# A change to a kernel

A Trainium2 kernel in raw Bass. Each change is traced through the code before it is run; then its result is given, and at the end why.

## The kernel

This version passes the check below. Parts that the changes do not touch are left out, as marked.

~~~python
from contextlib import ExitStack
import concourse.bass as bass
from concourse import mybir
ALU = mybir.AluOpType
# ... lines 5 to 10 stand in the diff
CAP = 64
LN_EPS = 1e-5
# ... lines 13 to 15 left out
CHUNK = 32
NONE = -32768.0
def macaron_kernel(nc, x, w_qkv, b_qkv, w_out, b_out, gate_wT, gate_b, w1T, w2T, w3T, ws1T, ws2T, ws3T, out):
    B, L, D = x.shape
    T = B * L
    NI = T // P
    NE = gate_wT.shape[1]
    I = w1T.shape[2]
    NS = NE * CAP // P
    E = D // HEADS
    VW = HEADS * (E + 1)
    HV = VW // 2
    NQ = L // P
# ... lines 29 to 34 stand in the diff
    with ctx:
        def sb(name, shape, dt=F32):
            return ctx.enter_context(nc.sbuf_tensor(name, shape, dt))
        def sem(name):
            return ctx.enter_context(nc.semaphore(name))
        rows_d = nc.dram_tensor("rows_d", (T, D), F32, kind="Internal").ap()
        planes_d = [nc.dram_tensor(f"planes{f}_d", (4 * T, D), F32, kind="Internal").ap() for f in range(2)]
        attn_d = nc.dram_tensor("attn_d", (T, D), F32, kind="Internal").ap()
        X = sb("X", [P, NI, D])
        A = sb("A", [P, NI, D])
        XT = sb("XT", [P, T])
        Bb = sb("Bb", [P, NE * RW])
        Cb = sb("Cb", [P, 2 * NI * (NE + 2)])
        Eb = sb("Eb", [P, NE * NI])
        w1s = sb("w1s", [P, NE, I])
        w3s = sb("w3s", [P, NE, I])
        w2s = sb("w2s", [I, NE, D])
        ring = sb("ring", [P, 2 * (P + I + I + P)])
        ident = sb("ident", [P, P])
        before = sb("before", [P, P])
        causal = sb("causal", [P, CHUNK])
# ... lines 56 to 62 stand in the diff
        plane0 = sb("plane0", [P, 1])
        gate_s = sb("gate_s", [P, NE])
        gateb = sb("gateb", [P, NE])
        ws1s = sb("ws1s", [P, 2 * I])
        ws3s = sb("ws3s", [P, 2 * I])
        ws2s = sb("ws2s", [I, 2, D])
# ... lines 69 to 73 left out
        st = sb("st", [P, 8, NI])
        top8 = sb("top8", [P, NI, 8])
        st2 = sb("st2", [P, 6, NE])
        sl = sb("sl", [P, 3, NS])
        tok_i = sb("tok_i", [P, NS], I32)
# ... lines 79 to 99 stand in the diff
        o += 2 * I
# ... lines 101 to 106 stand in the diff
        o = NQ * NC * VW
        HTB, KT, QT0 = (Bb[:, o + k * L:o + (k + 1) * L] for k in range(3))
        SW = Cb[:, 0:NQ * NC * VW].rearrange("p (q c v) -> p q c v", q=NQ, c=NC)
# ... lines 110 to 115 left out
        spare = w3s[:, :, :].rearrange("p e i -> p (e i)")
        QT1, EK, RK = (spare[:, k * L:(k + 1) * L] for k in range(3))
        QT = (QT0, QT1)
# ... lines 119 to 135 stand in the diff
        xT_sb = sem("xT_sb")
        rows_out = sem("rows_out")
        logits_ps = sem("logits_ps")
        shifted = sem("shifted")
        exp_done = sem("exp_done")
        totals = sem("totals")
        base_ps = sem("base_ps")
        table_ready = sem("table_ready")
        look_ps = sem("look_ps")
        slots_ready = sem("slots_ready")
        gathered = [sem(f"gathered{k}") for k in range(8)]
        xbT_ps = sem("xbT_ps")
        xbT_sb = sem("xbT_sb")
# ... lines 149 to 151 left out
        gT_ps = sem("gT_ps")
        gT_sb = sem("gT_sb")
        y_ps = sem("y_ps")
# ... lines 155 to 166 stand in the diff
        qT_ps = sem("qT_ps")
        kT_ps = sem("kT_ps")
# ... lines 169 to 193 left out
        oo_stored = sem("oo_stored")
        attn_in = sem("attn_in")
# ... lines 196 to 207 stand in the diff
            sp.dma_start(ws3s[:, :], ws3T).then_inc(small_in, 16)
            sp.dma_start(ws2s[:, :, :], ws2T).then_inc(small_in, 16)
            sp.dma_start(wqkv[:, :], w_qkv).then_inc(small_in, 16)
            sp.dma_start(wout[:, :], w_out).then_inc(small_in, 16)
            sp.dma_start(bq[:, 0:1], b_qkv[0:D].rearrange("(p a) -> p a", a=1)).then_inc(small_in, 16)
            sp.dma_start(bq[:, 1:2], b_qkv[D:2 * D].rearrange("(p a) -> p a", a=1)).then_inc(small_in, 16)
            sp.dma_start(bq[:, 2:3], b_qkv[0:D].rearrange("(p a) -> p a", a=1)).then_inc(small_in, 16)
            sp.dma_start(bv[:, :], b_qkv[2 * D:3 * D].rearrange("(a e) -> a e", a=1).broadcast_to([P, D])).then_inc(small_in, 16)
            sp.dma_start(bo[:, :], b_out.rearrange("(a e) -> a e", a=1).broadcast_to([P, D])).then_inc(small_in, 16)
            def clear_planes(f):
                for k in range(4):
                    dst = planes_d[f][k * T:(k + 1) * T, :].rearrange("(p a i) d -> p a (i d)", p=P, i=4)
# ... lines 220 to 251 stand in the diff
            made = [0]
            def then(ins):
                made[0] += 1
                ins.then_inc(const_step, 1)
                pool.wait_ge(const_step, made[0])
# ... lines 257 to 259 left out
            def count(t, base, pattern, per_partition):
                then(pool.iota(t, pattern=pattern, base=base, channel_multiplier=per_partition,
                               allow_small_or_imprecise_dtypes=True))
# ... lines 263 to 275 left out
            keep(chm[:, :], ALU.is_ge, 0, [[-CHUNK, NC]], 1, 0.0)
            keep(chm[:, :], ALU.is_ge, CHUNK - 1, [[CHUNK, NC]], -1, 0.0)
            own3 = own[:, :].rearrange("p (g j f) -> p j g f", g=4, j=4)
# ... lines 279 to 294 stand in the diff
                    n = f * (NS // 2) + s // 2
                    if n:
                        pool.wait_ge(added[s % 2], 16 * n)
                    pool.indirect_dma_start(out=planes_d[f], in_=Y[:, s, :], in_offset=None,
                                            out_offset=bass.IndirectOffsetOnAxis(ap=put_i[:, s:s + 1], axis=0),
                                            bounds_check=4 * T - 1, oob_is_err=False,
                                            compute_op=ALU.add).then_inc(added[s % 2], 16)
                LAG = 6
                for s in range(NS + LAG):
                    if s < NS:
# ... lines 305 to 307 left out
                        pool.indirect_dma_start(out=A[:, s, :], out_offset=None, in_=rows_d,
                                                in_offset=bass.IndirectOffsetOnAxis(ap=tok_i[:, s:s + 1], axis=0),
# ... lines 310 to 317 stand in the diff
                        pool.wait_ge(o_ps, PRIMED + b)
                        for c in range(NC):
                            pool.tensor_tensor(out=VX[:, :, :, c, :].rearrange("p q h f -> p (q h) f"),
                                               in0=VN[par].rearrange("p q h f -> p (q h) f"),
                                               in1=chm[:, c:c + 1].unsqueeze(2).broadcast_to([P, NQ * HEADS, E + 1]),
                                               op=ALU.mult).then_inc(vx_ready, 1)
                    with pool.Fori(0, B // 2) as i:
                        block_diagonal(2 * i, 0)
                        block_diagonal(2 * i + 1, 1)
# ... lines 327 to 356 stand in the diff
                        act.wait_ge(gated, f * NS + s - 1)
                    act.activation(SG[s % 2], bank[2 + s % 2][:, 0:I], ACT.Silu)\
                        .then_inc(silu_done, 1)
                def copy_gT(s):
# ... lines 361 to 373 stand in the diff
                    if 1 <= s <= NS:
# ... lines 375 to 386 stand in the diff
            act.sem_inc(kn_sb, PRIMED)
            def slice_h(b):
                act.wait_ge(v_ps, PRIMED + b)
                act.activation(HTB, XT[:, bass.ds(b * L, L)], ACT.Copy).then_inc(hTb_sb, 1)
            def features(b):
                act.wait_ge(qT_ps, b + 1)
                act.wait_ge(q_ready, PRIMED + b)
                act.activation(EQ, bank[0][:, :], ACT.Exp, bias=bq[:, 2:3], scale=QS).then_inc(q_read, 1)
                act.activation(RQ, bank[0][:, :], ACT.Relu, bias=bq[:, 2:3], scale=QS).then_inc(q_read, 1)
                act.wait_ge(kT_ps, b + 1)
                act.wait_ge(k_ready, PRIMED + b)
                act.activation(EK, bank[1][:, :], ACT.Exp, bias=bq[:, 1:2]).then_inc(k_read, 1)
                act.activation(RK, bank[1][:, :], ACT.Relu, bias=bq[:, 1:2]).then_inc(k_read, 1)
            def split_q(b, par):
                act.wait_ge(q_ready, PRIMED + b + 1)
                act.wait_ge(sc_ps, PRIMED + 4 * b)
                for j in range(4):
                    act.activation(Q4[:, j, :], QT[par], ACT.Copy, scale=hm[:, j:j + 1]).then_inc(q4_ready, 1)
            def copy_kn(b):
                act.wait_ge(kn_ps, b + 1)
                act.wait_ge(kv_ps, PRIMED + NQ * b)
                act.activation(KN.rearrange("p q k -> p (q k)"), bank[3][:, :], ACT.Copy).then_inc(kn_sb, 1)
            def copy_anT(b):
                act.wait_ge(anT_ps, PRIMED + b + 1)
                act.wait_ge(pr_ps, PRIMED + b)
                act.activation(AT, bank[3][:, :], ACT.Copy).then_inc(anT_sb, 1)
# ... lines 413 to 435 left out
            ffn(1)
        @block.tensor
# ... lines 438 to 476 stand in the diff
                        pe.wait_ge(gated, f * NS + s - 1)
                    for w, off in ((w1s, 0), (w3s, I)):
                        for k in range(2):
                            ins = pe.matmul(bank[2 + s % 2][CAP * k:CAP * k + CAP, off:off + I], XBT[s % 2][:, CAP * k:CAP * k + CAP],
                                            w[:, 2 * s + k, :], start=True, stop=True)
# ... lines 482 to 517 stand in the diff
                    if 1 <= s <= NS:
                        hidden(s - 1)
                    if 2 <= s <= NS + 1:
# ... lines 521 to 533 stand in the diff
                pe.wait_ge(hTb_sb, b + 1)
                if not (isinstance(b, int) and b == 0):
# ... lines 536 to 539 left out
                pe.matmul(bank[0][:, :], wqkv[:, 0:D], HTB, start=True, stop=True).then_inc(qT_ps, 1)
                pe.matmul(bank[1][:, :], wqkv[:, D:2 * D], HTB, start=True, stop=True).then_inc(kT_ps, 1)
# ... lines 542 to 565 left out
            def step(b, par, first=False, last=False):
# ... lines 567 to 572 left out
                for g in range(4):
                    rows = slice(32 * g, 32 * g + 32)
# ... lines 575 to 610 left out
                for half in range(2):
                    for c in range(NC):
                        for q in range(NQ):
                            t0 = q * P + c * CHUNK
                            dst = bank[4 + half][32 * q:32 * q + 32, c * HV:(c + 1) * HV]
# ... lines 616 to 635 left out
        def _(dve):
            steps = [0]
            def then(ins):
                steps[0] += 1
                ins.then_inc(dve_step, 1)
                dve.wait_ge(dve_step, steps[0])
            def over(v, n):
                return v.unsqueeze(2).broadcast_to([P, v.shape[1], n])
# ... lines 644 to 671 stand in the diff
                dve.tensor_tensor(BI[:, :, 0:NE], scores, gateb[:, :].unsqueeze(1).broadcast_to([P, NI, NE]), ALU.add)
                dve.memset(BI[:, :, NE:NE + 1], -1e30)
# ... lines 674 to 679 left out
                for i in range(NI):
# ... lines 681 to 688 stand in the diff
                dve.tensor_tensor(st2[:, 1, :], CUM[:, :, NI - 1], st2[:, 0, :], ALU.subtract).then_inc(totals, 1)
                dve.wait_ge(base_ps, f + 1)
                then(dve.tensor_copy(st2[:, 2, :], bank[6][:, 0:NE]))
                then(dve.tensor_tensor(st2[:, 3, :], st2[:, 2, :], st2[:, 1, :], ALU.add))
# ... lines 693 to 702 stand in the diff
                    bk = bank[2 + s0 // PER][:, 0:n * RW].rearrange("p (s r) -> p s r", s=n)
                    dve.tensor_scalar(LE[:, s0:s0 + n, :], bk[:, :, 0:NI], c_of_p[:, 0:1], None, ALU.is_le)
# ... lines 705 to 720 left out
                dve.memset(st[:, 0, :], 0.0).then_inc(slots_ready, 1)
                def gate(s):
                    dve.wait_ge(silu_done, f * NS + s + 1)
                    if s >= 2:
                        dve.wait_ge(gT_ps, f * NS + s - 1)
# ... lines 726 to 760 stand in the diff
                then(dve.memset(v, 1.0))
# ... lines 762 to 764 left out
            def feature(b, k, e, r, dst, last_readers):
                dve.wait_ge((q_read, k_read)[k], 2 * (b + 1))
                dve.tensor_scalar(e, e, 1.0, FEAT_EPS, ALU.min, ALU.add).then_inc(phi_step, 1)
                dve.wait_ge(phi_step, 2 * b + k + 1)
                dve.wait_ge(*last_readers)
                dve.tensor_tensor(dst, e, r, ALU.add).then_inc((q_ready, k_ready)[k], 1)
            def value(b, par):
# ... lines 772 to 775 left out
                dve.tensor_tensor(VN[par][:, :, :, 0:E],
                                  bank[2][:, :].rearrange("p (q h f) -> p q h f", q=NQ, h=HEADS),
                                  bv[:, :].rearrange("p (h f) -> p h f", h=HEADS).unsqueeze(1)
                                  .broadcast_to([P, NQ, HEADS, E]), ALU.add).then_inc(v_ready, 1)
# ... lines 780 to 784 left out
            def project_bias(b):
                dve.wait_ge(pr_ps, PRIMED + b + 1)
                dve.wait_ge(oo_stored, PRIMED + b)
                dve.tensor_tensor(OO.rearrange("p (c d) -> p c d", c=NC),
                                  bank[3][:, :].rearrange("p (c d) -> p c d", c=NC),
                                  bo[:, :].unsqueeze(1).broadcast_to([P, NC, D]), ALU.add).then_inc(oo_ready, 1)
            def step(b, par, first=False, last=False):
# ... lines 792 to 802 left out
                for q in range(NQ):
# ... lines 804 to 810 left out
                    if q < NQ - 1:
                        dve.tensor_tensor(SB[:, q + 1, :], SB[:, q, :], SW[:, q, NC - 1, :], ALU.add).then_inc(sb_ready, 1)
                    else:
                        dve.memset(st[:, 0, 0:1], 0.0).then_inc(sb_ready, 1)
# ... lines 815 to 821 left out
                for k in range(2):
# ... lines 823 to 825 left out
                    dve.tensor_scalar(den, ob[:, :, E], DEN_EPS, None, ALU.add).then_inc(o_step, 1)
                    dve.wait_ge(o_step, 4 * b + 2 * k + 1)
                    dve.reciprocal(rec, den).then_inc(o_step, 1)
                    dve.wait_ge(o_step, 4 * b + 2 * k + 2)
                    dve.tensor_tensor(AN[:, :, k * 8 * E:(k + 1) * 8 * E].rearrange("p c (h f) -> p c h f", h=8),
                                      bank[4 + k][:, 0:NC * HV].rearrange("p (c h f) -> p c h f", c=NC, h=8)[:, :, :, 0:E],
                                      rec.rearrange("p (c h) -> p c h", c=NC).unsqueeze(3)
                                      .broadcast_to([P, NC, 8, E]), ALU.mult).then_inc(an_ready, 1)
# ... lines 834 to 837 left out
            with dve.Fori(0, (B - 2) // 2) as i:
                step(2 * i + 1, 1)
# ... lines 840 to 849 stand in the diff
    from concourse import mybir as _mybir
# ... lines 851 to 878 left out
~~~

## The check

Each version is built for the chip and then run in the instruction-level simulator with its race detector on. The run must end, and the outputs must be finite and agree with the reference within bounds. A version can fail by a data race, a semaphore race, a deadlock, NaN or inf, wrong values, a read of memory that it has not written, or a refusal by the build. The simulator fills memory that was never written with NaN and refuses most reads of bytes that still belong to an earlier tile.

## Change 1, to the kernel above

~~~diff
--- before.py
+++ after.py
@@ -5,6 +5,7 @@
 ACT = mybir.ActivationFunctionType
 AX = mybir.AxisListType.X
 F32 = mybir.dt.float32
+BF16 = mybir.dt.bfloat16
 I32 = mybir.dt.int32
 P = 128
 TOPK = 6
@@ -29,6 +30,11 @@
     NC = P // CHUNK
     RW = 2 * NI + 1
     PER = 7
+    NG = 4
+    GI = NI // NG
+    NSH = NI // 4
+    EARLY = 6
+    BASE_AFTER = 4
     QS = float(E) ** -0.5
     STATES = ((0, 2), (6, 7))
     ctx = ExitStack()
@@ -56,7 +62,6 @@
         own = sb("own", [P, VW])
         chm = sb("chm", [P, NC])
         hm = sb("hm", [P, 4])
-        slot_c = sb("slot_c", [P, CAP])
         col_i = sb("col_i", [P, NI])
         c_of_p = sb("c_of_p", [P, 1])
         tok0 = sb("tok0", [P, 1])
@@ -79,21 +84,25 @@
         put_i = sb("put_i", [P, NS], I32)
         eps = sb("eps", [P, 1])
         zeros = sb("zeros", [P, 4 * D])
+        PL = sb("PL", [P, NI * D])
+        slot_ce = sb("slot_ce", [P, CAP, NE], BF16)
+        bnd = sb("bnd", [P, 2, NE], BF16)
+        bn = sb("bn", [P, NI, 6])
+        mv = sb("mv", [P, NI, 2])
         A_flat = A[:, :, :].rearrange("p i d -> p (i d)")
         R = Bb[:, :].rearrange("p (e r) -> p e r", e=NE)
         Y = Bb[:, 0:NS * D].rearrange("p (s d) -> p s d", s=NS)
-        SQ = Cb[:, 0:NI * D].rearrange("p (i d) -> p i d", i=NI)
         BI = Cb[:, 0:NI * (NE + 2)].rearrange("p (i e) -> p i e", i=NI)
         RP = Cb[:, NI * (NE + 2):2 * NI * (NE + 2)].rearrange("p (i e) -> p i e", i=NI)
         OH = Cb[:, 0:NE * CAP].rearrange("p (e c) -> p e c", e=NE)
-        OH2 = A_flat.rearrange("p (e c) -> p e c", e=NE)
+        HE = NE // 2
+        GE, LT = (A_flat[:, 2048 + 1024 * k:3072 + 1024 * k].bitcast(BF16).rearrange("p (c e) -> p c e", c=CAP)
+                  for k in range(2))
         EX = Eb[:, :].rearrange("p (i e) -> p i e", i=NI)
         M = Eb[:, :].rearrange("p (e i) -> p e i", e=NE)
         CUM = A_flat[:, 0:NE * NI].rearrange("p (e i) -> p e i", e=NE)
         LE = A_flat[:, 0:NS * NI].rearrange("p (s i) -> p s i", s=NS)
         G = A_flat[:, NS * NI:2 * NS * NI].rearrange("p (s i) -> p s i", s=NS)
-        SH = [Eb[0:I, 1024 * k:1024 * k + 512] for k in range(2)]
-        HS = [Eb[0:I, 512 + 1024 * k:1024 + 1024 * k] for k in range(2)]
         XBT = [ring[:, k * P:(k + 1) * P] for k in range(2)]
         o = 2 * P
         SG = [ring[:, o + k * I:o + (k + 1) * I] for k in range(2)]
@@ -101,6 +110,9 @@
         GA = [ring[:, o + k * I:o + (k + 1) * I] for k in range(2)]
         o += 2 * I
         GT = [ring[0:I, o + k * P:o + (k + 1) * P] for k in range(2)]
+        SH, H3, HS0, HS1 = (PL[0:I, 512 * k:512 * k + 512] for k in range(4))
+        HS = (HS0, HS1)
+        ZB = PL[:, 2048:2560]
         PR = A_flat[:, 0:4 * L]
         Q4 = A_flat[:, 4 * L:8 * L].rearrange("p (j t) -> p j t", j=4)
         VX = Bb[:, 0:NQ * NC * VW].rearrange("p (q h c f) -> p q h c f", q=NQ, h=HEADS, c=NC)
@@ -119,17 +131,21 @@
         VN = [v.rearrange("p (q h f) -> p q h f", q=NQ, h=HEADS) for v in (VN0, spare[:, 3 * L:3 * L + NQ * VW])]
         AN = ring[:, 0:L].rearrange("p (c k) -> p c k", c=NC)
         bank = [ctx.enter_context(nc.psum_tensor(f"bank{k}", [P, 512], F32)) for k in range(8)]
-        x_in = sem("x_in")
+        part_in = [sem(f"part_in{g}") for g in range(NG)]
         small_in = sem("small_in")
+        stats_ready = sem("stats_ready")
+        mult_done = sem("mult_done")
+        sh_read = sem("sh_read")
+        sh_copied = sem("sh_copied")
+        z_read = sem("z_read")
+        x_free = sem("x_free")
+        group_ready = sem("group_ready")
         w_in = sem("w_in")
         zero_set = sem("zero_set")
         planes_zero = sem("planes_zero")
         const_step = sem("const_step")
         const_done = sem("const_done")
         dve_step = sem("dve_step")
-        centred = sem("centred")
-        squared = sem("squared")
-        var_ready = sem("var_ready")
         std_ready = sem("std_ready")
         normed = sem("normed")
         xT_ps = sem("xT_ps")
@@ -155,12 +171,9 @@
         y_sb = sem("y_sb")
         added = [sem(f"added{k}") for k in range(2)]
         sh_ps = sem("sh_ps")
-        sh_silu = sem("sh_silu")
         sh_gated = sem("sh_gated")
         z_ps = sem("z_ps")
         z_added = sem("z_added")
-        plane_in = [sem(f"plane_in{k}") for k in range(4)]
-        x_ready = sem("x_ready")
         out_done = sem("out_done")
         PRIMED = 1
         hTb_sb = sem("hTb_sb")
@@ -196,12 +209,15 @@
         x_blk = x.rearrange("b l d -> (b l) d").rearrange("(p i) d -> p i d", p=P)
         out_blk = out.rearrange("b l d -> (b l) d").rearrange("(p i) d -> p i d", p=P)
         rows_blk = rows_d.rearrange("(p i) d -> p i d", p=P)
-        attn_blk = attn_d.rearrange("(p i) d -> p i d", p=P)
+        PLANES = (A_flat, PL[:, :], Cb[:, 0:T], Bb[:, 0:T])
         N_SMALL = 12
+        def shared_banks(g, k):
+            return (0, 1) if k == 0 or g >= EARLY else (4, 5)
         block = ctx.enter_context(nc.Block())
         @block.sync
         def _(sp):
-            sp.dma_start(X[:, :, :], x_blk).then_inc(x_in, 16)
+            for g in range(NG):
+                sp.dma_start(X[:, GI * g:GI * g + GI, :], x_blk[:, GI * g:GI * g + GI, :]).then_inc(part_in[g], 16)
             sp.dma_start(gate_s[:, :], gate_wT).then_inc(small_in, 16)
             sp.dma_start(gateb[:, :], gate_b.rearrange("(a e) -> a e", a=1).broadcast_to([P, NE])).then_inc(small_in, 16)
             sp.dma_start(ws1s[:, :], ws1T).then_inc(small_in, 16)
@@ -220,32 +236,39 @@
                     sp.dma_start(dst, zeros[:, :].unsqueeze(1).broadcast_to([P, NI // 4, 4 * D])).then_inc(planes_zero, 16)
             sp.wait_ge(zero_set, 1)
             clear_planes(0)
-            for dst, src in ((w1s, w1T), (w3s, w3T), (w2s, w2T)):
-                sp.dma_start(dst[:, :, :], src).then_inc(w_in, 16)
             for f in range(2):
-                sp.wait_ge(normed, 2 * f + 1)
-                sp.dma_start(rows_blk, A[:, :, :]).then_inc(rows_out, 16)
+                for g in range(NG):
+                    sp.wait_ge(normed, NG * 2 * f + g + 1)
+                    sp.dma_start(rows_blk[:, GI * g:GI * g + GI, :], A[:, GI * g:GI * g + GI, :]).then_inc(rows_out, 16)
+                if f == 0:
+                    for dst, src in ((w1s, w1T), (w3s, w3T), (w2s, w2T)):
+                        sp.dma_start(dst[:, :, :], src).then_inc(w_in, 16)
                 for k in range(2):
                     sp.wait_ge(added[k], 16 * (NS // 2) * (f + 1))
-                sp.wait_ge(z_added, NI // 4 * (f + 1))
-                for k, buf in enumerate((A_flat, XT[:, :], Cb[:, 0:T], Bb[:, 0:T])):
-                    sp.dma_start(buf, planes_d[f][k * T:(k + 1) * T, :].rearrange("(p i) d -> p (i d)", p=P))\
-                        .then_inc(plane_in[k], 16)
+                for g in range(NG):
+                    cols = slice(g * GI * D, (g + 1) * GI * D)
+                    for k, buf in enumerate(PLANES):
+                        src = planes_d[f][k * T:(k + 1) * T, :].rearrange("(p i) d -> p (i d)", p=P)
+                        sp.dma_start(buf[:, cols], src[:, cols]).then_inc(part_in[g], 16)
                 if f == 0:
                     clear_planes(1)
                     sp.sem_inc(oo_stored, PRIMED)
-                    with sp.Fori(0, B) as b:
+                    for b in range(B):
                         sp.wait_ge(oo_ready, PRIMED + b + 1)
                         for q in range(NQ):
-                            sp.dma_start(attn_d[bass.ds(b * L + q * P, P), :].rearrange("(c t) d -> t c d", t=CHUNK),
+                            sp.dma_start(attn_d[b * L + q * P:b * L + (q + 1) * P, :].rearrange("(c t) d -> t c d", t=CHUNK),
                                          OO[32 * q:32 * q + 32, :].rearrange("p (c d) -> p c d", c=NC)).then_inc(attn_out, 16)
                         sp.wait_ge(attn_out, 16 * NQ * (b + 1))
                         sp.sem_inc(oo_stored, 1)
-                    sp.dma_start(A[:, :, :], attn_blk).then_inc(attn_in, 16)
+                        rows = slice(P // B * b, P // B * (b + 1))
+                        sp.wait_ge(group_ready, NG)
+                        sp.dma_start(PL[rows, :], attn_d[b * L:(b + 1) * L, :].rearrange("(p i) d -> p (i d)", p=P // B))\
+                            .then_inc(attn_in, 16)
                     sp.dma_start(w3s[:, :, :], w3T).then_inc(w_in, 16)
-            sp.wait_ge(x_ready, 3)
-            sp.dma_start(out_blk, X[:, :, :]).then_inc(out_done, 16)
-            sp.wait_ge(out_done, 16)
+            for g in range(NG):
+                sp.wait_ge(group_ready, NG + g + 1)
+                sp.dma_start(out_blk[:, GI * g:GI * g + GI, :], X[:, GI * g:GI * g + GI, :]).then_inc(out_done, 16)
+            sp.wait_ge(out_done, 16 * NG)
             sp.wait_ge(planes_zero, 16 * 8)
         @block.gpsimd
         def _(pool):
@@ -279,16 +302,29 @@
             then(pool.tensor_tensor(out=hm[:, :], in0=own3[:, :, 0, 0], in1=own3[:, :, 1, 0], op=ALU.add))
             for k in (2, 3):
                 then(pool.tensor_tensor(out=hm[:, :], in0=hm[:, :], in1=own3[:, :, k, 0], op=ALU.add))
-            count(slot_c[:, :], 0, [[1, CAP]], 0)
             count(col_i[:, :], 0, [[1, NI]], 0)
             for k in range(2):
                 count(c_of_p[k * CAP:(k + 1) * CAP, :], 0, [[0, 1]], 1)
                 then(pool.memset(plane0[k * CAP:(k + 1) * CAP, :], float(k * T)))
             count(tok0[:, :], int(NONE), [[0, 1]], NI)
+            count(slot_ce[:, :, :], 0, [[1, CAP], [0, NE]], 0)
             pool.memset(st2[:, 5, :], 0.0).then_inc(const_done, 1)
             for f in range(2):
+                def shared(g):
+                    for k in range(2):
+                        n = (f * NSH + g) * 2 + k
+                        pool.wait_ge(sh_copied, 2 * n + 2)
+                        if g:
+                            pool.wait_ge(z_ps, f * NSH + g)
+                        pool.tensor_tensor(out=HS[k], in0=SH, in1=H3, op=ALU.mult).then_inc(sh_gated, 1)
+                    pool.wait_ge(z_read, f * NSH + g + 1)
+                    xs = X[:, 4 * g:4 * g + 4, :].rearrange("p i d -> p (i d)")
+                    pool.tensor_tensor(out=xs, in0=xs, in1=ZB, op=ALU.add).then_inc(z_added, 1)
+                pool.wait_ge(normed, NG * (2 * f + 1))
+                for g in range(EARLY):
+                    shared(g)
                 pool.wait_ge(slots_ready, f + 1)
-                pool.wait_ge(rows_out, 16 * (f + 1))
+                pool.wait_ge(rows_out, 16 * NG * (f + 1))
                 pool.wait_ge(planes_zero, 16 * 4 * (f + 1))
                 def add(s):
                     pool.wait_ge(y_sb, f * NS + s + 1)
@@ -310,8 +346,10 @@
                                                 bounds_check=T - 1, oob_is_err=False).then_inc(gathered[s % 8], 16)
                     if s >= LAG:
                         add(s - LAG)
+                    if s in (2, 3):
+                        shared(EARLY + s - 2)
                 if f == 0:
-                    pool.wait_ge(x_ready, 1)
+                    pool.wait_ge(group_ready, NG)
                     pool.sem_inc(vx_ready, PRIMED)
                     def block_diagonal(b, par):
                         pool.wait_ge(v_ready, b + 1)
@@ -327,30 +365,49 @@
         @block.scalar
         def _(act):
             act.wait_ge(const_done, 1)
-            def norm(n):
-                act.wait_ge(centred, n + 1)
-                act.activation(SQ, A[:, :, :], ACT.Square).then_inc(squared, 1)
-                act.wait_ge(var_ready, n + 1)
-                act.activation(st[:, 3, :], st[:, 2, :], ACT.Sqrt, bias=eps[:, 0:1], scale=1.0 / D).then_inc(std_ready, 1)
-            def xT(n, token_order):
-                for g in range(NI // 4):
-                    act.wait_ge(xT_ps, n * (NI // 4) + g + 1)
-                    if token_order:
-                        dst = XT[:, :].rearrange("d (p i) -> d i p", i=NI)[:, 4 * g:4 * g + 4, :]
-                        src = bank[g % 2][:, :].rearrange("d (i p) -> d i p", i=4)
-                    else:
-                        dst, src = XT[:, 512 * g:512 * g + 512], bank[g % 2][:, :]
-                    act.activation(dst, src, ACT.Copy).then_inc(xT_sb, 1)
+            def norm(n, token_order):
+                def copies(j):
+                    for g in (2 * j, 2 * j + 1):
+                        act.wait_ge(xT_ps, n * NSH + g + 1)
+                        if token_order:
+                            dst = XT[:, :].rearrange("d (p i) -> d i p", i=NI)[:, 4 * g:4 * g + 4, :]
+                            src = bank[g % 2][:, :].rearrange("d (i p) -> d i p", i=4)
+                        else:
+                            dst, src = XT[:, 512 * g:512 * g + 512], bank[g % 2][:, :]
+                        act.activation(dst, src, ACT.Copy).then_inc(xT_sb, 1)
+                for j in range(NG):
+                    act.wait_ge(stats_ready, NG * n + j + 1)
+                    act.activation(st[:, 3, GI * j:GI * j + GI], mv[:, GI * j:GI * j + GI, 1], ACT.Sqrt,
+                                   bias=eps[:, 0:1]).then_inc(std_ready, 1)
+                    if j:
+                        copies(j - 1)
+                copies(NG - 1)
             def ffn(f):
-                norm(2 * f)
-                xT(2 * f, False)
-                act.wait_ge(shifted, f + 1)
-                act.activation(Eb[:, :], Eb[:, :], ACT.Exp).then_inc(exp_done, 1)
+                norm(2 * f, False)
+                for g in range(NG):
+                    act.wait_ge(shifted, NG * f + g + 1)
+                    ex = EX[:, GI * g:GI * g + GI, :]
+                    act.activation(ex, ex, ACT.Exp).then_inc(exp_done, 1)
+                def shared(g):
+                    for k in range(2):
+                        n = (f * NSH + g) * 2 + k
+                        b1, b3 = shared_banks(g, k)
+                        act.wait_ge(sh_ps, n + 1)
+                        if n:
+                            act.wait_ge(sh_gated, n)
+                        act.activation(SH, bank[b1][0:I, :], ACT.Silu).then_inc(sh_copied, 1)
+                        act.activation(H3, bank[b3][0:I, :], ACT.Copy).then_inc(sh_copied, 1)
+                    act.wait_ge(z_ps, f * NSH + g + 1)
+                    if f * NSH + g:
+                        act.wait_ge(z_added, f * NSH + g)
+                    act.activation(ZB, bank[7][:, :], ACT.Copy, scale=0.5).then_inc(z_read, 1)
+                for g in range(NSH):
+                    shared(g)
                 def copy_xbT(s):
                     act.wait_ge(xbT_ps, f * NS + s + 1)
                     if s >= 2:
                         act.wait_ge(h_ps, f * NS + s - 1)
-                    act.activation(XBT[s % 2], bank[0][:, 0:P], ACT.Copy).then_inc(xbT_sb, 1)
+                    act.activation(XBT[s % 2], bank[(0, 5)[s % 2]][:, 0:P], ACT.Copy).then_inc(xbT_sb, 1)
                 def silu(s):
                     act.wait_ge(h_ps, f * NS + s + 1)
                     if s >= 2:
@@ -361,13 +418,7 @@
                     act.wait_ge(gT_ps, f * NS + s + 1)
                     if s >= 2:
                         act.wait_ge(y_ps, f * NS + s - 1)
-                    act.activation(GT[s % 2], bank[1][0:I, 0:P], ACT.Copy).then_inc(gT_sb, 1)
-                def shared(g, k):
-                    n = (f * (NI // 4) + g) * 2 + k
-                    act.wait_ge(sh_ps, n + 1)
-                    if n >= 2:
-                        act.wait_ge(sh_gated, n - 1)
-                    act.activation(SH[k], bank[5][0:I, :], ACT.Silu).then_inc(sh_silu, 1)
+                    act.activation(GT[s % 2], bank[(1, 6)[s % 2]][0:I, 0:P], ACT.Copy).then_inc(gT_sb, 1)
                 for s in range(NS + 3):
                     if s < NS:
                         copy_xbT(s)
@@ -375,12 +426,9 @@
                         silu(s - 1)
                     if 2 <= s <= NS + 1:
                         copy_gT(s - 2)
-                    if s % 4 < 2 and s < NS:
-                        shared(s // 4, s % 4)
             ffn(0)
-            norm(1)
-            xT(1, True)
-            act.wait_ge(xT_sb, 2 * (NI // 4))
+            norm(1, True)
+            act.wait_ge(xT_sb, 2 * NSH)
             act.wait_ge(small_in, 16 * N_SMALL)
             act.activation(bq[:, 2:3], bq[:, 2:3], ACT.Copy, scale=QS).then_inc(bq_scaled, 1)
             act.wait_ge(bq_scaled, 1)
@@ -438,39 +486,86 @@
         def _(pe):
             pe.wait_ge(const_done, 1)
             pe.wait_ge(small_in, 16 * N_SMALL)
-            def xT(n):
-                pe.wait_ge(normed, n + 1)
-                for g in range(NI // 4):
-                    if g >= 2:
-                        pe.wait_ge(xT_sb, n * (NI // 4) + g - 1)
-                    for i in range(4 * g, 4 * g + 4):
-                        ins = pe.transpose(bank[g % 2][:, (i % 4) * P:(i % 4 + 1) * P], A[:, i, :], ident[:, :])
-                    ins.then_inc(xT_ps, 1)
+            def xT(n, g):
+                pe.wait_ge(normed, NG * n + g // 2 + 1)
+                if g >= 2:
+                    pe.wait_ge(xT_sb, n * NSH + g - 1)
+                for i in range(4 * g, 4 * g + 4):
+                    ins = pe.transpose(bank[g % 2][:, (i % 4) * P:(i % 4 + 1) * P], A[:, i, :], ident[:, :])
+                ins.then_inc(xT_ps, 1)
             def ffn(f):
-                xT(2 * f)
-                for g in range(NI // 8):
-                    pe.wait_ge(xT_sb, 2 * f * (NI // 4) + 2 * g + 2)
+                def logits(g):
+                    pe.wait_ge(xT_sb, 2 * f * NSH + 2 * g + 2)
                     for i in range(8 * g, 8 * g + 8):
                         ins = pe.matmul(bank[2 + g][:, (i % 8) * NE:(i % 8 + 1) * NE], XT[:, i * P:(i + 1) * P],
                                         gate_s[:, :], start=True, stop=True)
                     ins.then_inc(logits_ps, 1)
-                pe.wait_ge(totals, f + 1)
-                pe.matmul(bank[6][:, 0:NE], before[:, :], st2[:, 1, :], start=True, stop=True).then_inc(base_ps, 1)
-                pe.wait_ge(table_ready, f + 1)
-                for s in range(NS):
+                for g in range(NG):
+                    xT(2 * f, 2 * g)
+                    xT(2 * f, 2 * g + 1)
+                    if g:
+                        logits(g - 1)
+                logits(NG - 1)
+                def shared_hidden(g, k):
+                    n = (f * NSH + g) * 2 + k
+                    if g == EARLY and k == 0:
+                        pe.wait_ge(sh_copied, 2 * n)
+                    if g == 0 and k == 1:
+                        pe.wait_ge(shifted, NG * (f + 1))
+                    if g and g < EARLY:
+                        pe.wait_ge(sh_copied, 2 * (n - 1))
+                    if g >= EARLY:
+                        pe.wait_ge(sh_copied, 2 * n)
+                    for w, bk in zip((ws1s, ws3s), shared_banks(g, k)):
+                        ins = pe.matmul(bank[bk][0:I, :], w[:, k * I:(k + 1) * I], XT[:, 512 * g:512 * g + 512],
+                                        start=True, stop=True)
+                    ins.then_inc(sh_ps, 1)
+                def shared_out(g):
+                    n = f * NSH + g
+                    pe.wait_ge(sh_gated, 2 * n + 2)
+                    if n:
+                        pe.wait_ge(z_read, n)
+                    for i in range(4):
+                        for k in range(2):
+                            ins = pe.matmul(bank[7][:, i * D:(i + 1) * D], HS[k][:, i * P:(i + 1) * P], ws2s[:, k, :],
+                                            start=(k == 0), stop=(k == 1))
+                    ins.then_inc(z_ps, 1)
+                def base():
+                    pe.wait_ge(totals, f + 1)
+                    pe.matmul(bank[6][:, 0:NE], before[:, :], st2[:, 1, :], start=True, stop=True).then_inc(base_ps, 1)
+                def look_up():
+                    pe.wait_ge(sh_copied, 4 * (f * NSH + EARLY))
+                    for s in range(NS):
+                        if s % (NS // 2) == 0:
+                            pe.wait_ge(table_ready, 2 * f + s // (NS // 2) + 1)
+                        for k in range(2):
+                            e = 2 * s + k
+                            ins = pe.matmul(bank[2 + s // PER][CAP * k:CAP * k + CAP, (s % PER) * RW:(s % PER + 1) * RW],
+                                            OH[:, e, :], R[:, e, :], start=True, stop=True)
+                        if s % PER == PER - 1 or s == NS - 1:
+                            ins.then_inc(look_ps, 1)
+                for g in range(EARLY):
                     for k in range(2):
-                        e = 2 * s + k
-                        ins = pe.matmul(bank[2 + s // PER][CAP * k:CAP * k + CAP, (s % PER) * RW:(s % PER + 1) * RW],
-                                        OH[:, e, :], R[:, e, :], start=True, stop=True)
-                    if s % PER == PER - 1 or s == NS - 1:
-                        ins.then_inc(look_ps, 1)
+                        shared_hidden(g, k)
+                        if k == 0 and g:
+                            shared_out(g - 1)
+                    if g == BASE_AFTER:
+                        base()
+                shared_out(EARLY - 1)
+                look_up()
+                for g in range(EARLY, NSH):
+                    for k in range(2):
+                        shared_hidden(g, k)
+                    shared_out(g)
+                pe.wait_ge(sh_copied, 4 * (f + 1) * NSH)
+                pe.wait_ge(z_read, (f + 1) * NSH)
                 pe.wait_ge(slots_ready, f + 1)
                 pe.wait_ge(w_in, 48 + 16 * f)
                 def xb_turn(s):
                     pe.wait_ge(gathered[s % 8], 16 * (f * (NS // 8) + s // 8 + 1))
-                    if s >= 1:
-                        pe.wait_ge(xbT_sb, f * NS + s)
-                    pe.transpose(bank[0][:, 0:P], A[:, s, :], ident[:, :]).then_inc(xbT_ps, 1)
+                    if s >= 2:
+                        pe.wait_ge(xbT_sb, f * NS + s - 1)
+                    pe.transpose(bank[(0, 5)[s % 2]][:, 0:P], A[:, s, :], ident[:, :]).then_inc(xbT_ps, 1)
                 def hidden(s):
                     pe.wait_ge(xbT_sb, f * NS + s + 1)
                     if s >= 2:
@@ -482,36 +577,17 @@
                     ins.then_inc(h_ps, 1)
                 def g_turn(s):
                     pe.wait_ge(gated, f * NS + s + 1)
-                    if s >= 1:
-                        pe.wait_ge(gT_sb, f * NS + s)
-                    pe.transpose(bank[1][0:I, 0:P], GA[s % 2], ident[:, :]).then_inc(gT_ps, 1)
+                    if s >= 2:
+                        pe.wait_ge(gT_sb, f * NS + s - 1)
+                    pe.transpose(bank[(1, 6)[s % 2]][0:I, 0:P], GA[s % 2], ident[:, :]).then_inc(gT_ps, 1)
                 def expert_out(s):
                     pe.wait_ge(gT_sb, f * NS + s + 1)
-                    if s >= 1:
-                        pe.wait_ge(y_sb, f * NS + s)
+                    if s >= 2:
+                        pe.wait_ge(y_sb, f * NS + s - 1)
                     for k in range(2):
-                        ins = pe.matmul(bank[4][CAP * k:CAP * k + CAP, 0:D], GT[s % 2][:, CAP * k:CAP * k + CAP],
+                        ins = pe.matmul(bank[(4, 7)[s % 2]][CAP * k:CAP * k + CAP, 0:D], GT[s % 2][:, CAP * k:CAP * k + CAP],
                                         w2s[:, 2 * s + k, :], start=True, stop=True)
                     ins.then_inc(y_ps, 1)
-                def shared_hidden(g, k):
-                    n = (f * (NI // 4) + g) * 2 + k
-                    if n >= 1:
-                        pe.wait_ge(sh_gated, n)
-                    for w, bk in ((ws1s, 5), (ws3s, 6)):
-                        ins = pe.matmul(bank[bk][0:I, :], w[:, k * I:(k + 1) * I], XT[:, 512 * g:512 * g + 512],
-                                        start=True, stop=True)
-                    ins.then_inc(sh_ps, 1)
-                def shared_out(g):
-                    n = f * (NI // 4) + g
-                    pe.wait_ge(sh_gated, 2 * n + 2)
-                    if n:
-                        pe.wait_ge(z_added, n)
-                    for i in range(4):
-                        for k in range(2):
-                            ins = pe.matmul(zbank[:, i * D:(i + 1) * D], HS[k][:, i * P:(i + 1) * P], ws2s[:, k, :],
-                                            start=(k == 0), stop=(k == 1))
-                    ins.then_inc(z_ps, 1)
-                zbank = bank[7]
                 for s in range(NS + 3):
                     if s < NS:
                         xb_turn(s)
@@ -521,13 +597,10 @@
                         g_turn(s - 2)
                     if s >= 3:
                         expert_out(s - 3)
-                    if s % 4 < 2 and s < NS:
-                        shared_hidden(s // 4, s % 4)
-                    if s % 4 == 3 and s < NS:
-                        shared_out(s // 4)
             ffn(0)
-            xT(1)
-            pe.wait_ge(xT_sb, 2 * (NI // 4))
+            for g in range(NSH):
+                xT(1, g)
+            pe.wait_ge(xT_sb, 2 * NSH)
             for s in (v_ps, sc_ps, kv_ps, pr_ps, o_ps, anT_ps):
                 pe.sem_inc(s, PRIMED)
             def project(b):
@@ -644,28 +717,60 @@
             dve.memset(zeros[:, :], 0.0).then_inc(zero_set, 1)
             dve.memset(top8[:, :, :], 0.0)
             def norm(n):
-                then(dve.tensor_reduce(st[:, 0, :], X[:, :, :], AX, ALU.add))
-                then(dve.tensor_scalar(st[:, 1, :], st[:, 0, :], 1.0 / D, None, ALU.mult))
-                dve.tensor_tensor(A[:, :, :], X[:, :, :], over(st[:, 1, :], D), ALU.subtract).then_inc(centred, 1)
-                dve.wait_ge(squared, n + 1)
-                dve.tensor_reduce(st[:, 2, :], SQ, AX, ALU.add).then_inc(var_ready, 1)
-                dve.wait_ge(std_ready, n + 1)
-                then(dve.reciprocal(st[:, 4, :], st[:, 3, :]))
-                dve.tensor_tensor(A[:, :, :], A[:, :, :], over(st[:, 4, :], D), ALU.mult).then_inc(normed, 1)
+                def update(g):
+                    xg = X[:, GI * g:GI * g + GI, :].rearrange("p i d -> p (i d)")
+                    cols = slice(g * GI * D, (g + 1) * GI * D)
+                    if n == 0:
+                        dve.wait_ge(part_in[g], 16)
+                        return
+                    if n == 2:
+                        dve.wait_ge(attn_in, 16 * B)
+                        then(dve.tensor_tensor(xg, xg, PL[:, cols], ALU.add))
+                        return
+                    dve.wait_ge(z_added, NSH * (1 + n // 2))
+                    dve.wait_ge(part_in[g], 16 + 64 * (1 + n // 2))
+                    for buf in PLANES:
+                        then(dve.tensor_tensor(xg, xg, buf[:, cols], ALU.add))
+                    dve.memset(st[:, 0, 0:1], 0.0).then_inc(group_ready, 1)
+                def stats(g):
+                    for i in range(GI * g, GI * g + GI):
+                        ins = dve.bn_stats(bn[:, i, :], X[:, i, :])
+                    then(ins)
+                    for i in range(GI * g, GI * g + GI):
+                        ins = dve.bn_aggr(mv[:, i, :], bn[:, i, :])
+                    ins.then_inc(stats_ready, 1)
+                def normalise(g):
+                    dve.wait_ge(std_ready, NG * n + g + 1)
+                    cols = slice(GI * g, GI * g + GI)
+                    then(dve.reciprocal(st[:, 4, cols], st[:, 3, cols]))
+                    for i in range(GI * g, GI * g + GI):
+                        ins = dve.tensor_scalar(A[:, i, :], X[:, i, :], mv[:, i, 0:1], st[:, 4, i:i + 1],
+                                                ALU.subtract, ALU.mult)
+                    ins.then_inc(normed, 1)
+                for g in range(NG):
+                    update(g)
+                    if n < 3:
+                        stats(g)
+                        if g:
+                            normalise(g - 1)
+                if n < 3:
+                    normalise(NG - 1)
             def ffn(f):
+                norm(2 * f)
                 if f == 0:
-                    dve.wait_ge(x_in, 16)
                     dve.wait_ge(const_done, 1)
                     dve.wait_ge(small_in, 16 * N_SMALL)
-                norm(2 * f)
-                for g in range(NI // 8):
-                    dve.wait_ge(logits_ps, f * (NI // 8) + g + 1)
-                    lg = bank[2 + g][:, :].rearrange("p (i e) -> p i e", i=8)
-                    then(dve.tensor_reduce(st[:, 5, 8 * g:8 * g + 8], lg, AX, ALU.max))
-                    ins = dve.tensor_tensor(EX[:, 8 * g:8 * g + 8, :], lg, over(st[:, 5, 8 * g:8 * g + 8], NE), ALU.subtract)
-                ins.then_inc(shifted, 1)
-                dve.wait_ge(exp_done, f + 1)
-                then(dve.tensor_reduce(st[:, 6, :], EX, AX, ALU.add))
+                for g in range(NG):
+                    dve.wait_ge(logits_ps, NG * f + g + 1)
+                    lg = bank[2 + g][:, :].rearrange("p (i e) -> p i e", i=GI)
+                    tiles = slice(GI * g, GI * g + GI)
+                    then(dve.tensor_reduce(st[:, 5, tiles], lg, AX, ALU.max))
+                    dve.tensor_tensor(EX[:, tiles, :], lg, over(st[:, 5, tiles], NE), ALU.subtract).then_inc(shifted, 1)
+                for g in range(NG):
+                    dve.wait_ge(exp_done, NG * f + g + 1)
+                    tiles = slice(GI * g, GI * g + GI)
+                    ins = dve.tensor_reduce(st[:, 6, tiles], EX[:, tiles, :], AX, ALU.add)
+                then(ins)
                 then(dve.reciprocal(st[:, 7, :], st[:, 6, :]))
                 scores = R[:, :, NI:2 * NI].rearrange("p e i -> p i e")
                 then(dve.tensor_tensor(scores, EX, over(st[:, 7, :], NE), ALU.mult))
@@ -681,8 +786,8 @@
                     ins = dve.match_replace(RP[:, i, :], top8[:, i, :], BI[:, i, :], -3e30)
                 then(ins)
                 then(dve.tensor_tensor(M.rearrange("p e i -> p i e"), RP[:, :, 0:NE], BI[:, :, 0:NE], ALU.not_equal))
-                dve.wait_ge(rows_out, 16 * (f + 1))
-                dve.wait_ge(xT_ps, (2 * f + 1) * (NI // 4))
+                dve.wait_ge(rows_out, 16 * NG * (f + 1))
+                dve.wait_ge(xT_ps, (2 * f + 1) * NSH)
                 then(dve.tensor_tensor_scan(A_flat[:, 0:NE * NI], Eb[:, :], Eb[:, :], 0.0, ALU.add, ALU.max))
                 dve.memset(st2[:, 0, 0:1], 0.0)
                 then(dve.tensor_copy(st2[:, 0, 1:NE], CUM[:, 0:NE - 1, NI - 1]))
@@ -693,10 +798,15 @@
                 then(dve.tensor_tensor(st2[:, 4, :], st2[:, 2, :], st2[:, 0, :], ALU.subtract))
                 dve.tensor_tensor(R[:, :, 0:NI], CUM, over(st2[:, 4, :], NI), ALU.add)
                 then(dve.tensor_scalar(R[:, :, 2 * NI], st2[:, 0, :], 0.0, tok0[:, 0:1], ALU.mult, ALU.add))
-                c_all = slot_c[:, :].unsqueeze(1).broadcast_to([P, NE, CAP])
-                dve.tensor_tensor(OH, c_all, over(st2[:, 2, :], CAP), ALU.is_ge)
-                then(dve.tensor_tensor(OH2, c_all, over(st2[:, 3, :], CAP), ALU.is_lt))
-                dve.tensor_tensor(OH, OH, OH2, ALU.mult).then_inc(table_ready, 1)
+                then(dve.tensor_scalar(bnd[:, :, :], st2[:, 2:4, :], float(CAP), None, ALU.min))
+                for h in range(2):
+                    ex = slice(HE * h, HE * h + HE)
+                    c_h = slot_ce[:, :, ex]
+                    dve.tensor_tensor(GE, c_h, bnd[:, 0:1, ex].broadcast_to([P, CAP, HE]), ALU.is_ge)
+                    then(dve.tensor_tensor(LT, c_h, bnd[:, 1:2, ex].broadcast_to([P, CAP, HE]), ALU.is_lt))
+                    ins = dve.tensor_tensor(OH[:, ex, :].rearrange("p e c -> p c e"), GE, LT, ALU.mult)
+                    ins.then_inc(table_ready, 1)
+                    dve.wait_ge(table_ready, 2 * f + h + 1)
                 for s0 in range(0, NS, PER):
                     n = min(PER, NS - s0)
                     dve.wait_ge(look_ps, f * -(-NS // PER) + s0 // PER + 1)
@@ -726,35 +836,12 @@
                     dve.tensor_tensor(GA[s % 2], SG[s % 2], bank[2 + s % 2][:, I:2 * I], ALU.mult).then_inc(gated, 1)
                 def weigh(s):
                     dve.wait_ge(y_ps, f * NS + s + 1)
-                    dve.tensor_scalar(Y[:, s, :], bank[4][:, 0:D], sl[:, 2, s:s + 1], None, ALU.mult).then_inc(y_sb, 1)
-                def shared_gate(g, k):
-                    dve.wait_ge(sh_silu, (f * (NI // 4) + g) * 2 + k + 1)
-                    if g:
-                        dve.wait_ge(z_ps, f * (NI // 4) + g)
-                    dve.tensor_tensor(HS[k], SH[k], bank[6][0:I, :], ALU.mult).then_inc(sh_gated, 1)
-                def shared_add(g):
-                    dve.wait_ge(z_ps, f * (NI // 4) + g + 1)
-                    xs = X[:, 4 * g:4 * g + 4, :].rearrange("p i d -> p (i d)")
-                    dve.scalar_tensor_tensor(out=xs, in0=bank[7][:, :], scalar=0.5, in1=xs, op0=ALU.mult,
-                                             op1=ALU.add).then_inc(z_added, 1)
+                    dve.tensor_scalar(Y[:, s, :], bank[(4, 7)[s % 2]][:, 0:D], sl[:, 2, s:s + 1], None, ALU.mult).then_inc(y_sb, 1)
                 for s in range(NS + 3):
                     if 1 <= s <= NS:
                         gate(s - 1)
                     if s >= 3:
                         weigh(s - 3)
-                    if s % 4 < 2 and s < NS:
-                        shared_gate(s // 4, s % 4)
-                    if s % 4 == 3 and s < NS:
-                        shared_add(s // 4)
-                dve.wait_ge(z_added, (f + 1) * (NI // 4))
-                Xf = X[:, :, :].rearrange("p i d -> p (i d)")
-                for k, buf in enumerate((A_flat, XT[:, :], Cb[:, 0:T], Bb[:, 0:T])):
-                    dve.wait_ge(plane_in[k], 16 * (f + 1))
-                    ins = dve.tensor_tensor(Xf, Xf, buf, ALU.add)
-                    if k < 3:
-                        then(ins)
-                ins.then_inc(x_ready, 1)
-                dve.wait_ge(x_ready, 1 + 2 * f)
             ffn(0)
             norm(1)
             for v in VN:
@@ -840,10 +927,8 @@
                 step(2 * i + 2, 0)
             step(B - 1, 1, last=True)
             project_bias(B - 1)
-            dve.wait_ge(attn_in, 16)
-            dve.tensor_tensor(X[:, :, :], X[:, :, :], A[:, :, :], ALU.add).then_inc(x_ready, 1)
-            dve.wait_ge(x_ready, 2)
             ffn(1)
+            norm(3)
 def kernel(**inputs):
     import numpy as _np
     import concourse.bacc as _bacc
~~~

### Trace

1. Hunks in order.
- `BF16`; `NG=4`, `GI`, `NSH`, `EARLY=6`, `BASE_AFTER=4`.
- `slot_c` goes; `PL`, `slot_ce`, `bnd`, `bn`, `mv` come; `GE`/`LT` are bf16 views of `A_flat[2048:4096]`.
- `SH`, `H3`, `HS`, `ZB` lie in `PL`.
- Semaphores: `part_in[g]`, `stats_ready`, `sh_copied`, `z_read`, `group_ready` come; `plane_in`, `x_ready` go.
- SP: grouped loads and stores; `PL` replaces `XT` as plane buffer and takes `attn_d`; the `z_added` wait is removed.
- Pool: `slot_ce` iota; `shared(g)` multiplies into `HS` and adds `ZB` into `X`.
- ACT: grouped Sqrt, copies, Exp; `SH`, `H3`, `ZB` copies.
- PE: shared expert moved ahead; banks (0,5), (1,6), (4,7) alternate.
- DVE: `bn_stats` norm with `update`; one-hot table in halves; `norm(3)`.

2. Shapes. The old `OH2 = A_flat` gives NE·CAP = NI·D. `8*NE` fills a 512 bank, so NE=64; D=128, NI=32, T=4096, NS=32, L=512, B=8, GI=8, NSH=8. `GE` is 1024 fp32 = 2048 bf16 = CAP×HE = 64×32. `PL[rows, :]` is 16 partitions × 32 tokens = 512 = L. SBUF grows by about 25 KiB; `I` and lines 69 to 73 are not printed, so no total can be formed.

3. Counts. `normed` gains 4 per norm: SP waits `NG*2*f+g+1` (1..4, 9..12), pool waits 4 and 12, PE waits `NG*n+g//2+1`. `part_in[g]` reaches 16, 80, 144; DVE waits 16, `16+64*1`, `16+64*2`, each a full count. `rows_out` is awaited only at 64 and 128, `attn_in` only at 128. `group_ready` counts 4 in n=1 and 4 in n=3; the stores wait 5..8. No wait can be met by a partial set of DMAs.

4. Norm. Does `normalise` read a stale `mv`? It waits `std_ready`, which ACT raises after waiting `stats_ready`, attached to the last `bn_aggr`. `then(reciprocal)` guards `st[:, 4]`. In n=1, `normalise(g-1)` writes `A` columns of group g-1, which `update(g-1)` has already read under `then`; the DMAs still landing target other columns. `bn_aggr` must yield mean and population variance; the Trainium skill does not say.

5. One-hot table. `bnd` is clipped to 64, exact in bf16, and slots run 0..63, so both comparisons keep their value. `GE`/`LT` avoid `CUM` (0:2048). Half 1 rewrites them after `wait_ge(table_ready, 2*f+h+1)`. `look_up` s<16 reads experts 0..31, `Cb[0:2048]`, while DVE writes `Cb[2048:4096]`: disjoint. Pool fills `slot_ce` under `then` before `const_done`, which DVE waits for after `norm(0)`.

6. Deadlock in the shared chain, f=0. PE issues hidden n=0, n=1, n=2 (needs `sh_copied`≥2), out(0) (needs `sh_gated`≥2), n=3 (≥4), n=4 (≥6), out(1). ACT copies n=0, then n=1 after `sh_gated`≥1, then `ZB` after `z_ps`≥1, then n=2. Pool multiplies n=0, n=1, adds after `z_read`≥1. Every wait points backwards. For g=6, ACT n=13 needs `sh_gated`≥13, raised by pool at s=2 after `slots_ready`. That depends on `look_ps`, which PE issues before hidden(6). The waits in lines 305 to 307 are left out. No cycle shows.

7. PSUM in the shared phase. n=0 writes banks 0,1 after `logits(3)` waited `xT_sb`≥8. n=1 writes banks 4,5 after `shifted`≥4, so the logits are read. For 0<g<6, `sh_copied ≥ 2*(n-1)` covers n-2, the last user of the pair. `look_up` writes banks 2..6 after `sh_copied`≥24; bank 6 was copied under `then` before `table_ready`. g=6,7 wait `2*n` on banks 0,1. Bank 7 waits `z_read`≥n. In `shared_out` each pair k=0,1 closes before the next `start`, which clears bits and not data.

8. PSUM in the expert loop. PE first waits `sh_copied`≥32, `z_read`≥8 and `slots_ready`, freeing banks 0,1,7 and 2..6. At s=2 `xbT_sb`≥1, at s=31 ≥30: the copy of s-2, same bank. `gT_sb` and `y_sb` follow that pattern, and readers and writers use matching `s % 2` tuples.

9. `PL` among the compute engines. ACT rewrites `SH`/`H3` after `sh_gated`≥n; pool rewrites `HS` after `z_ps ≥ f*NSH+g`; ACT rewrites `ZB` after `z_added ≥ f*NSH+g`. The attention load waits `group_ready`≥4. For f=1 the first `SH` write follows `shifted`, behind all four `update` reads of n=2. All operands on pool are SBUF, as that engine requires.

10. The removed line `sp.wait_ge(z_added, NI // 4 * (f + 1))`. SP now waits only `added[k]` and then writes all of `PL` as plane 1. Who last touches each part?
- `SH`, `H3` (0:1024): pool, n=15, signalled by `sh_gated`=16. PE waits for it in out(7), and `y_ps`, `y_sb`, `added` follow. Ordered.
- `HS` (1024:2048): PE out(7), then `z_ps`, `z_read`=8, which PE waits before the experts. Ordered.
- `ZB` (2048:2560): `pool.tensor_tensor(out=xs, in0=xs, in1=ZB, ...).then_inc(z_added, 1)` in `shared(7)`, at s=3, raising `z_added` to 8.

11. Who waits for `z_added`=8? ACT's last wait in f=0 is for 7. PE no longer waits on it. DVE waits for 8 in `update` at n=1, which only consumes the plane DMA and does not gate it. ACT waits for 8 only in f=1. So the load of group 2, `PL[:, 2048:3072]`, is linked to that read by one thing: pool issued its later indirect DMAs after the `tensor_tensor`, and SP waits for their `added`.

12. Is that link an order? The Trainium skill, GPSIMD Engine Reference, warns that a Pool instruction's completion gates only what waits on its semaphore, and that a core starts the next instruction while other cores are still on the previous one. It also states that a pair of Q7 cores generates DMA descriptors. By these two statements alone, a later pool DMA finishing does not show that all eight cores finished reading `ZB`. The waits in `add(s)` are on `y_sb` and `added`, neither downstream of `z_added`=8. No printed semaphore orders this write after the read, and f=1 repeats it at 16. In time the gap spans most of the expert loop, so values would probably be right; the exposure is to the race detector.

13. Remaining places. `X` is written by pool after `normed`≥4 and read by DVE after `z_added`≥8. `VX` in `Bb` waits `group_ready`≥4. The weights now load after the row stores, and PE still waits `w_in`≥48. In n=2, `A` is rewritten after `attn_in`=128, which follows the last `oo_ready`.

14. Weighing. Counts, banks, shapes and the wait graph close on quoted lines. One access does not: the plane-1 DMA into `PL[:, 2048:3072]` against pool's last read of `ZB`, whose guard the diff deleted. The missing edge is there on every schedule. It passes unnoticed only if a pool DMA is counted as ordered behind earlier pool compute, or if lines 305 to 307 supply the wait. The forecast is a data race on `PL` at the end of `ffn(0)`.

Verdict before the run: it fails with a data race (chance of passing: 40 in 100).

### Result

The version failed with a data race.

~~~text
RaceCondition: Single-core race (core 0)
WRITE(PL) without proper synchronization with prior op READ(PL) which is Pool instruction #60, but this WRITE is only synchronized with Pool instructions through #59. The current op is SDMA packets on HWDGE queue of SP (qSPDynamicHW) engines 0,1,2,3,4,5,6,7,8,9,10,11,12,13,14,15 (#36 on engine 0).
Prior Instruction I-350 :  PL TensorTensor wait:S[z_read]>=8 out=[dt.float32@X_set+3584:[[4096, 128], [1, 512]]] in=[dt.float32@X_set+3584:[[4096, 128], [1, 512]], dt.float32@PL_set+2048:[[4096, 128], [1, 512]]] op=AluOpType.add  update:S[z_added]++1
Current Instruction I-95 :  SP DMACopy out=[dt.float32@PL_set+2048:[[4096, 128], [1, 1024]]] in=[dt.float32@planes0_d_set+526336:[[4096, 128], [1, 1024]]] queue=qSPDynamicHW mode=Copy oob_is_err=True cce_op=AluOpType.bypass single_packet=False ant_dge_precooked=True  update:S[part_in2]+=16
~~~

## Trying a fix

Steps 10 to 12 found this fault. Pool #60 is `shared(7)`: it waits `z_read` for 8 and reads `PL+2048` as `ZB`. SP's `part_in2` load overwrites it, ordered through #59 only. SP must wait for `z_added` 8, then 16.

~~~diff
--- before.py
+++ after.py
@@ -246,4 +246,5 @@
                 for k in range(2):
                     sp.wait_ge(added[k], 16 * (NS // 2) * (f + 1))
+                sp.wait_ge(z_added, NSH * (f + 1))
                 for g in range(NG):
                     cols = slice(g * GI * D, (g + 1) * GI * D)
~~~

`z_added` rises once per `shared(g)`, eight times in each `ffn`, so the waits for 8 and 16 are met only after the last read of `ZB`. Pool needs nothing that SP issues after this wait, so no cycle arises, and the other loads into `PL` stay behind the same line. The remaining risk is a second fault, in attention or in the second `ffn`, that the first race hid; no printed line shows one. Chance of passing: 80 in 100.

The patched version passed the check.

The run confirms that the added wait closes the race and that no second fault appears in the simulator; it was not run on a chip. It cures the fault by restoring the missing edge. The wait stands in front of every plane load, so those that do not touch `ZB` wait for it too. "Pool needs nothing that SP issues after this wait" is false beyond the first pass: Pool's second pass needs `clear_planes(1)` and the row stores. Each awaited `z_added` count needs nothing that SP issues after the wait for that count, so no cycle arises.

## Why change 1 failed

Before the change, `sp.wait_ge(z_added, NI // 4 * (f + 1))` stood in front of the plane loads, and `PL` did not exist.

On a chip, all 32 scatter-adds of the pass are issued after that last add of `ZB` and must finish before the load, so real corruption looks unlikely (not run).

The trace in hindsight. The forecast was right, and steps 10 to 12 decided it. The result settles both doubts of step 14: a Pool DMA is not counted as ordered behind earlier Pool compute, and the left-out lines 305 to 307 supply no wait that orders the load. The patched version, one line apart, also settles in the simulator the `bn_aggr` doubt of step 4 and shows that the space which step 2 could not total suffices. Steps 2, 6 and 13 rested partly on inferred shapes or left-out lines. Step 12's remark that f=1 repeats the fault at 16 was not tested alone.

To carry over. When a change gives a scratch tile a second role as a DMA destination and drops a wait in front of that DMA, find the last reader or writer of each byte range and check that the issuing engine waits, directly or through a chain, on a completion that cannot come before that access has finished, most plainly on its own semaphore. To the race detector, the completion of DMAs that Pool issued later does not stand in for the completion of an earlier Pool compute instruction, unless Pool, before it issued them, had drained or had waited, directly or through a chain, on a completion that cannot come before that instruction has finished.
